# A change to a kernel

A Trainium2 kernel in Tile for eight cores. Each change is traced through the code before it is run; then its result is given, and at the end why.

## The inputs

From the reference program:

~~~python
kernel_name = 'mk_hybrid_d1_jaxref_r4_33d7ad'
~~~

The reference program's inputs, by name, type and shape, before any split over the cores:

~~~text
L0_attn_a_x: bfloat16 [8, 1024, 256]
L0_attn_a_wq: bfloat16 [256, 256]
L0_attn_a_bq: bfloat16 [256]
L0_attn_a_wk: bfloat16 [256, 256]
L0_attn_a_bk: bfloat16 [256]
L0_attn_a_wv: bfloat16 [256, 256]
L0_attn_a_bv: bfloat16 [256]
L0_attn_a_wo: bfloat16 [256, 256]
L0_attn_a_bo: bfloat16 [256]
L0_attn_a_w3d: bfloat16 [3, 256]
L0_attn_a_b3d: bfloat16 [3]
L0_attn_b_Wkqv: bfloat16 [16, 256, 48]
L0_attn_b_bkqv: bfloat16 [16, 48]
L0_ffn_W_r: bfloat16 [256, 256]
L0_ffn_W_k: bfloat16 [256, 256]
L0_ffn_W_v: bfloat16 [256, 256]
L0_ffn_mu_r: bfloat16 [256]
L0_ffn_mu_k: bfloat16 [256]
~~~

## The kernel

This version passes the check below.

~~~python
import concourse.bass as bass
import concourse.tile as tile
from concourse import mybir
F = mybir.ActivationFunctionType
A = mybir.AluOpType
AX = mybir.AxisListType
f32 = mybir.dt.float32
bf = mybir.dt.bfloat16
GROUPS = [list(range(8))]
EPS = 1e-5
LIMIT = 60.0
def input_shard_spec():
    return {"L0_attn_a_x": (("core_a", "core_b", "hbm"), None, None)}
class K:
    def __init__(self, tc, ins, outs):
        self.tc, self.nc, self.ins, self.outs = tc, tc.nc, ins, outs
    def dep(self, later, earlier, why="order"):
        self.tc.add_manual_dep(
            later.ins, earlier.ins.name,
            mybir.DependencyInfo(mybir.DependencyClass.NoSync, mybir.DependencyReason.DATA),
            reason=why)
    def cp(self, eng, out, in_):
        return self.nc.scalar.copy(out, in_) if eng == "a" else self.nc.vector.tensor_copy(out, in_)
    def load(self):
        nc, c, ins = self.nc, self.c, self.ins
        nc.scalar.preload_act_table_set("sqrt_and_others")
        x = ins["L0_attn_a_x"].rearrange("o (t p) d -> p (o t) d", p=128)
        self.x1 = c.tile([128, 8, 256], bf, name="x1")
        for b in range(4):
            nc.sync.dma_start(out=self.x1[:, 2 * b:2 * b + 2, :], in_=x[:, 2 * b:2 * b + 2, :])
        self.w3 = c.tile([3, 256], bf, name="w3")
        nc.gpsimd.dma_start(out=self.w3[:], in_=ins["L0_attn_a_w3d"][:, :])
        self.nat, self.cols = {}, {}
        def nat(n, key, eng):
            t = c.tile([128, 2, 256], bf, name="nat_" + n)
            eng.dma_start(out=t[:], in_=ins[key].rearrange("(c p) d -> p c d", p=128))
            self.nat[n] = t
        def col(n, key, eng):
            t = c.tile([128, 2], bf, name="col_" + n)
            eng.dma_start(out=t[:], in_=ins[key].rearrange("(c p) -> p c", p=128))
            self.cols[n] = t
        nat("wo", "L0_attn_a_wo", nc.scalar)
        nat("wv", "L0_attn_a_wv", nc.scalar)
        nat("wk", "L0_ffn_W_k", nc.scalar)
        nat("wr", "L0_ffn_W_r", nc.sync)
        nat("wz", "L0_ffn_W_v", nc.sync)
        col("muk", "L0_ffn_mu_k", nc.sync)
        col("mur", "L0_ffn_mu_r", nc.sync)
        col("bv", "L0_attn_a_bv", nc.sync)
        self.bo = c.tile([1, 256], bf, name="bo")
        nc.sync.dma_start(out=self.bo[:], in_=ins["L0_attn_a_bo"].rearrange("(o d) -> o d", o=1))
        self.wq_nat = c.tile([128, 2, 16, 48], bf, name="wq_nat")
        wsrc = ins["L0_attn_b_Wkqv"].rearrange("h (c p) f -> p c h f", p=128)
        for cc in range(2):
            nc.sync.dma_start(out=self.wq_nat[:, cc], in_=wsrc[:, cc])
        self.bk = c.tile([1, 16, 48], bf, name="bk")
        nc.sync.dma_start(out=self.bk[:], in_=ins["L0_attn_b_bkqv"].rearrange("(o h) f -> o h f", o=1))
    def consts(self):
        nc, c = self.nc, self.c
        self.ones = c.tile([128, 512], bf, name="ones")
        nc.vector.memset(self.ones[:], 1.0)
        idt = c.tile([128, 128], bf, name="idt")
        nc.vector.memset(idt[:], 1.0)
        nc.gpsimd.affine_select(idt[:], idt[:], pattern=[[1, 128]], compare_op=A.is_equal, fill=0.0,
                                base=0, channel_multiplier=-1)
        self.idt = idt
        self.mhalf = c.tile([128, 8], f32, name="mhalf")
        nc.vector.memset(self.mhalf[:], -0.5)
        self.negm = c.tile([128, 128], bf, name="negm")
        nc.vector.memset(self.negm[:], -1.0 / 256)
        self.RQ = c.tile([128, 8, 18], bf, name="RQ")
        self.RK = c.tile([128, 8, 18], bf, name="RK")
        nc.vector.memset(self.RQ[:], 1.0)
        nc.vector.memset(self.RK[:], 1.0)
        self.Vp = c.tile([128, 8, 257], bf, name="Vp")
        nc.vector.memset(self.Vp[:, :, 256:257], 1.0)
        self.rs1 = c.tile([128, 8], f32, name="rs1")
    def consts_late(self):
        nc, c = self.nc, self.c
        self.e0 = c.tile([128, 128], bf, name="e0")
        nc.gpsimd.memset(self.e0[:], 0.0)
        nc.gpsimd.memset(self.e0[0:1, :], 1.0)
        self.xnT = []
        for l in range(2):
            t = c.tile([128, 2, 1026], bf, name=f"xnT_f{l}")
            nc.gpsimd.memset(t[:, :, 0:2], 0.0)
            self.xnT.append(t)
        self.V = c.tile([128, 8, 16, 17], bf, name="V")
        nc.gpsimd.memset(self.V[:, :, :, 16:17], 1.0)
    def transposed(self, name):
        nc = self.nc
        src = self.nat[name]
        p = self.pm.tile([128, 2, 256], bf, tag="m", name="wT_ps")
        for dc in range(2):
            for cc in range(2):
                nc.tensor.transpose(p[:, cc, dc * 128:dc * 128 + 128], src[:, dc, cc * 128:cc * 128 + 128], self.idt[:])
        return p
    def weights_a(self):
        nc, c = self.nc, self.c
        p = self.pm.tile([128, 2, 4], bf, tag="m", name="w3_ps")
        for cc in range(2):
            nc.tensor.transpose(p[:, cc, 0:3], self.w3[:, cc * 128:cc * 128 + 128], self.idt[0:3, 0:3])
        w3T = c.tile([128, 2, 3], bf, name="w3T")
        nc.vector.tensor_copy(w3T[:], p[:, :, 0:3])
        p = self.pm.tile([128, 2, 3], f32, tag="m", name="w3c_ps")
        for cc in range(2):
            nc.tensor.matmul(p[:, cc, :], lhsT=self.idt[:], rhs=w3T[:, cc, :], start=True, stop=False)
            for c2 in range(2):
                nc.tensor.matmul(p[:, cc, :], lhsT=self.negm[:], rhs=w3T[:, c2, :], start=False, stop=c2 == 1)
        self.w3T = c.tile([128, 2, 3], bf, name="w3c")
        nc.vector.tensor_copy(self.w3T[:], p[:])
    def weights_vo1(self):
        nc, c = self.nc, self.c
        p = self.transposed("wo")
        self.woT = c.tile([128, 2, 256], bf, name="woT")
        nc.scalar.copy(self.woT[:], p[:])
    def weights_vo2(self):
        nc, c = self.nc, self.c
        woT = self.woT
        self.vo_ps = p = self.pm.tile([128, 2, 256], f32, tag="m", name="wvo_ps")
        for cc in range(2):
            for ec in range(2):
                nc.tensor.matmul(p[:, cc, :], lhsT=self.nat["wv"][:, ec, cc * 128:cc * 128 + 128], rhs=woT[:, ec, :],
                                 start=ec == 0, stop=ec == 1)
        self.wvo = c.tile([128, 2, 256], bf, name="wvo")
        nc.scalar.copy(self.wvo[:], p[:])
    def weights_vo3(self):
        nc, c = self.nc, self.c
        woT = self.woT
        for cc in range(2):
            p = self.pm.tile([128, 256], f32, tag="m", name="wvm_ps")
            nc.tensor.matmul(p[:], lhsT=self.idt[:], rhs=self.wvo[:, cc, :], start=True, stop=False)
            for c2 in range(2):
                nc.tensor.matmul(p[:], lhsT=self.negm[:], rhs=self.wvo[:, c2, :], start=False, stop=c2 == 1)
            if cc == 0:
                self.wvc = c.tile([128, 2, 256], bf, name="wvc")
            nc.scalar.copy(self.wvc[:, cc, :], p[:])
        pb = self.pm.tile([128, 256], f32, tag="m", name="ba_ps")
        bvb = c.tile([128, 2, 128], bf, name="bvb")
        nc.gpsimd.tensor_copy(bvb[:], self.cols["bv"][:, :, None].broadcast_to([128, 2, 128]))
        for ec in range(2):
            nc.tensor.matmul(pb[:], lhsT=bvb[:, ec, :], rhs=woT[:, ec, :], start=ec == 0, stop=False)
        nc.tensor.matmul(pb[:], lhsT=self.ones[0:1, 0:128], rhs=self.bo[:], start=False, stop=True)
        ba = c.tile([128, 256], f32, name="ba")
        nc.scalar.copy(ba[:], pb[:])
        self.ba = ba
    def x1bias(self, t):
        self.nc.gpsimd.tensor_tensor(self.x1b[:, t, :], self.x1[:, t, :], self.ba[:], A.add)
    def weights_ffn1(self, k):
        nc, c = self.nc, self.c
        n, mu = (("wk", "muk"), ("wr", "mur"))[k]
        m32 = c.tile([128, 2, 2], f32, name="mu_" + n)
        nc.gpsimd.tensor_copy(m32[:, 0, :], self.cols[mu][:])
        nc.gpsimd.tensor_scalar(m32[:, 1, :], self.cols[mu][:], -1.0, 1.0, A.mult, A.add)
        p = self.transposed(n)
        w = c.tile([128, 2, 2, 256], bf, name="fw_" + n)
        for s in range(2):
            for cc in range(2):
                nc.scalar.activation(w[:, s, cc, :], p[:, cc, :], F.Copy, scale=m32[:, s, cc:cc + 1])
        self.fw[n] = w
    def weights_ffn2(self):
        nc, c = self.nc, self.c
        p = self.transposed("wz")
        w = c.tile([128, 2, 256], bf, name="fw_wz")
        nc.scalar.activation(w[:], p[:], F.Copy, scale=0.5)
        self.fw["wz"] = w
    def weights_qkv(self):
        nc, c = self.nc, self.c
        self.wv_ = c.tile([128, 3, 2, 256], bf, name="wkqv")
        for f in range(3):
            for cc in range(2):
                nc.gpsimd.tensor_copy(self.wv_[:, f, cc].rearrange("p (h f) -> p h f", f=16),
                                      self.wq_nat[:, cc, :, 16 * f:16 * f + 16])
        self.bV = c.tile([128, 256], bf, name="bV")
        nc.gpsimd.memset(self.bV[:], 0.0)
        nc.gpsimd.tensor_copy(self.bV[0:1].rearrange("p (h f) -> p h f", f=16), self.bk[:, :, 32:48])
        bq = c.tile([1, 256], bf, name="bq")
        nc.gpsimd.tensor_copy(bq[:].rearrange("p (h f) -> p h f", f=16), self.bk[:, :, 16:32])
        pb = self.pm.tile([128, 2], f32, tag="m", name="bq_ps")
        for g in range(2):
            nc.tensor.matmul(pb[:, g:g + 1], lhsT=bq[:, 128 * g:128 * g + 128], rhs=self.e0[0:1, 0:1], start=True, stop=True)
        self.bQ = c.tile([128, 2], f32, name="bQ")
        nc.vector.tensor_scalar(self.bQ[:], pb[:], 0.25, None, A.mult)
    def head_masks(self):
        nc, c = self.nc, self.c
        ind = c.tile([128, 8], bf, name="ind")
        nc.gpsimd.memset(ind[:], 1.0)
        nc.gpsimd.affine_select(ind[:], ind[:], pattern=[[-16, 8]], compare_op=A.is_ge, fill=0.0, base=0,
                                channel_multiplier=1)
        nc.gpsimd.affine_select(ind[:], ind[:], pattern=[[16, 8]], compare_op=A.is_ge, fill=0.0, base=15,
                                channel_multiplier=-1)
        self.ind = ind
        self.ind4 = c.tile([128, 4], bf, name="ind4")
        nc.gpsimd.tensor_tensor(self.ind4[:], ind[:, 0:4], ind[:, 4:8], A.add)
    def head_masks2(self):
        nc, c = self.nc, self.c
        self.hm4 = c.tile([128, 4, 256], bf, name="hm4")
        nc.vector.tensor_copy(self.hm4[:], self.ind4[:, :, None].broadcast_to([128, 4, 256]))
    def head_masks3(self):
        nc, c = self.nc, self.c
        self.hm = c.tile([128, 8, 256], bf, name="hm")
        self.dep(nc.gpsimd.tensor_copy(self.hm[:], self.ind[:, :, None].broadcast_to([128, 8, 256])), self.lastpow)
    def clear_q(self, g, h):
        m = self.nc.gpsimd.memset(self.QT[:, g, h:h + 2, 256:512], 0.0)
        self.dep(m, self.gate)
    def stats(self, x, nt, rs=None):
        nc, w = self.nc, self.w
        st = w.tile([128, 2, 6], f32, tag="st", name="st")
        mv = w.tile([128, 2, 2], f32, tag="mv", name="mv")
        if rs is None:
            rs = w.tile([128, 2], f32, tag="rs", name="rs")
        ve = w.tile([128, 2], f32, tag="ve", name="ve")
        for t in range(nt):
            nc.vector.bn_stats(st[:, t, :], x[t])
        for t in range(nt):
            nc.vector.bn_aggr(mv[:, t, :], st[:, t, :])
        nc.vector.tensor_scalar(ve[:, 0:nt], mv[:, 0:nt, 1], EPS, None, A.add)
        self.lastpow = nc.gpsimd.tensor_tensor(rs[:, 0:nt], ve[:, 0:nt], self.mhalf[:, 0:nt], A.pow)
        return mv, rs
    def rawT(self, b):
        nc = self.nc
        p = self.pm.tile([128, 2, 256], bf, tag="m", name="xT_ps")
        for t in range(2):
            for cc in range(2):
                nc.tensor.transpose(p[:, cc, t * 128:t * 128 + 128], self.x1[:, 2 * b + t, cc * 128:cc * 128 + 128], self.idt[:])
        self.cp("a", self.aT[:, :, 256 * b:256 * b + 256], p[:])
    def pos(self):
        nc, w = self.nc, self.w
        nt = 8
        p = self.pm.tile([128, nt, 3], f32, tag="m", name="pos_ps")
        for t in range(nt):
            for cc in range(2):
                a = 128 * t
                nc.tensor.matmul(p[:, t, :], lhsT=self.aT[:, cc, a:a + 128], rhs=self.w3T[:, cc], start=cc == 0, stop=cc == 1)
        Q, R = self.RQ, self.RK
        Qv = Q[:, :, 0:12].rearrange("p t (a b j) -> p t a b j", a=2, b=2)
        Rv = R[:, :, 0:12].rearrange("p t (a b j) -> p t b a j", a=2, b=2)
        pr = w.tile([128, nt, 3], f32, tag="pr", name="pr")
        nc.vector.tensor_tensor(pr[:], p[:], self.rs1[:, :, None].broadcast_to([128, nt, 3]), A.mult)
        pb = pr[:, :, None, :].broadcast_to([128, nt, 2, 3])
        pt = w.tile([128, nt, 3], f32, tag="ptl", name="ptl")
        pq = w.tile([128, nt, 3], f32, tag="pq", name="pq")
        sv = w.tile([128, nt, 1], f32, tag="sv", name="sv")
        sr = w.tile([128, nt, 1], f32, tag="sr", name="sr")
        nc.vector.tensor_copy(Qv[:, :, 0], pb)
        nc.vector.tensor_tensor(Qv[:, :, 1], pb, Qv[:, :, 0], A.subtract)
        nc.vector.tensor_tensor(pt[:], Qv[:, :, 0, 0], Qv[:, :, 1, 0], A.add)
        nc.vector.tensor_scalar(Rv[:, :, 0], Qv[:, :, 0], -2.0, None, A.mult)
        nc.vector.tensor_tensor(pq[:], pt[:], pt[:], A.mult)
        nc.vector.tensor_scalar(Rv[:, :, 1], Qv[:, :, 1], -2.0, None, A.mult)
        nc.vector.reduce_sum(sv[:], pq[:], axis=AX.X)
        nc.vector.tensor_copy(Q[:, :, 12:13], sv[:])
        nc.vector.tensor_tensor(sr[:], sv[:], Q[:, :, 12:13], A.subtract)
        nc.vector.tensor_copy(Q[:, :, 13:14], sr[:])
        nc.vector.tensor_tensor(Q[:, :, 14:15], sr[:], Q[:, :, 13:14], A.subtract)
        nc.vector.tensor_copy(R[:, :, 15:18], Q[:, :, 12:15])
    def posT(self, b):
        nc = self.nc
        ps = self.pm.tile([18, 2, 256], bf, tag="m", name="posT_ps")
        for t in range(2):
            i = 2 * b + t
            nc.tensor.transpose(ps[:, 0, 128 * t:128 * t + 128], self.RQ[:, i], self.idt[:])
            nc.tensor.transpose(ps[:, 1, 128 * t:128 * t + 128], self.RK[:, i], self.idt[:])
        self.cp("d" if b % 2 == 0 else "a", self.RT[:, :, 256 * b:256 * b + 256], ps[:])
    def g_vproj(self, b, e):
        nc = self.nc
        p = self.pm.tile([128, 2, 256], f32, tag="m", name="vp_ps")
        for t in range(2):
            for cc in range(2):
                nc.tensor.matmul(p[:, t, :], lhsT=self.aT[:, cc, 256 * b + 128 * t:256 * b + 128 * t + 128],
                                 rhs=self.wvc[:, cc, :], start=cc == 0, stop=cc == 1)
        yield 1024, 0
        for t in range(2):
            i = 2 * b + t
            if e == "a":
                nc.scalar.activation(self.Vp[:, i, 0:256], p[:, t, :], F.Copy, scale=self.rs1[:, i:i + 1])
            else:
                nc.vector.tensor_scalar(self.Vp[:, i, 0:256], p[:, t, :], self.rs1[:, i:i + 1], None, A.mult)
        self.E(e, 662, 528)
    def dist(self, b):
        nc, w = self.nc, self.w
        n = 512 * b + 384
        d = self.c.tile([128, n], f32, name=f"dist{b}")
        out = []
        blocks = [(j, 256 * b, 256, 256 * j) for j in range(2 * b + 1)] + [(2 * b + 1, 256 * b + 128, 128, 256 * (2 * b + 1))]
        for lo in range(0, n, 1024):
            hi = min(n, lo + 1024)
            s = self.ps.tile([128, 1024], f32, tag="sc", name="sq_ps")
            for (j, q0, nq, off) in blocks:
                if lo <= off < hi:
                    nc.tensor.matmul(s[:, off - lo:off - lo + nq], lhsT=self.RT[:, 1, 128 * j:128 * j + 128],
                                     rhs=self.RT[:, 0, q0:q0 + nq], start=True, stop=True)
            nc.vector.tensor_scalar(d[:, lo:hi], s[:, 0:hi - lo], 0.0, None, A.max)
            out.append(nc.scalar.activation(d[:, lo:hi], d[:, lo:hi], F.Sqrt))
        self.d[b] = d
        return out
    def expa(self, b):
        nc = self.nc
        n = 512 * b + 384
        P = self.c.tile([128, n], bf, name=f"Pa{b}")
        out = [nc.scalar.activation(P[:], self.d[b][:], F.Exp, scale=-0.25)]
        for t in range(2):
            off = 256 * (2 * b) if t == 0 else 256 * (2 * b + 1)
            self.gate = nc.gpsimd.affine_select(P[:, off:off + 128], P[:, off:off + 128], pattern=[[1, 128]], compare_op=A.is_ge,
                                    fill=0.0, base=0, channel_multiplier=-1)
        self.Pa[b] = P
        return out
    def g_ava(self, i0, nt):
        nc, w = self.nc, self.w
        for i in range(i0, i0 + nt):
            b, t = i // 2, i % 2
            P = self.Pa[b]
            o = self.pm.tile([128, 257], f32, tag="m", name="oa_ps")
            for j in range(i + 1):
                off = 256 * j + 128 * t if j <= 2 * b else 256 * j
                nc.tensor.matmul(o[:], lhsT=P[:, off:off + 128], rhs=self.Vp[:, j, :], start=j == 0, stop=j == i)
                if j % 3 == 2 and j < i:
                    yield 768, 0
            yield 257 * (i % 3 + 1), 0
            rd = w.tile([128, 1], f32, tag="rd", name="rd")
            nc.vector.reciprocal(rd[:], o[:, 256:257])
            nc.vector.scalar_tensor_tensor(self.x2[:, i, :], o[:, 0:256], rd[:], self.x1b[:, i, :], A.mult, A.add)
            self.D(620)
    def D(self, ns, after=0.0):
        self.tD = max(self.tD, self.pe + 100, after) + ns + 50
        return self.tD
    def C(self, ns, after=0.0):
        self.tA = max(self.tA, self.pe + 120, after) + ns
        return self.tA
    def E(self, eng, d, a):
        return (self.C(a) if eng == "a" else self.D(d)) + 120
    def g_ln(self, x, nt, dst, e):
        ms = self.stats(x, nt)
        yield 0, self.D(480 * nt + 200) + 600 + 160 * nt
        nc, w = self.nc, self.w
        mv, rs = ms
        p = self.pm.tile([128, 2, 256], bf, tag="m", name="lnT_ps")
        xns = []
        for t in range(nt):
            xn = w.tile([128, 256], bf, tag="xn", name="xn")
            nc.vector.tensor_scalar(xn[:], x[t], mv[:, t, 0:1], rs[:, t:t + 1], A.subtract, A.mult)
            xns.append(xn)
        yield 0, self.D(256 * nt) + 100
        for t in range(nt):
            for cc in range(2):
                nc.tensor.transpose(p[:, cc, t * 128:t * 128 + 128], xns[t][:, cc * 128:cc * 128 + 128], self.idt[:])
        yield 256 * nt, 0
        self.cp(e, dst, p[:, :, 0:nt * 128])
        yield 0, self.E(e, 198 + 66 * nt, 478)
    def g_ffn(self, l, xin, xout, i0, nt, e):
        nc, w = self.nc, self.w
        T = self.xnT[l]
        n = nt * 128
        t0 = 2 + 128 * i0
        yield from self.g_ln([xin[:, i0 + t, :] for t in range(nt)], nt, T[:, :, t0:t0 + n], e)
        while self.shifted[l, "in"] < i0:
            yield 0, self.pe + 100
        self.shifted[l, "in"] = i0 + nt
        pk = self.pm.tile([128, 2, 256], f32, tag="m", name="k_ps")
        q = 0
        for m in range(2):
            for s in range(2):
                for cc in range(2):
                    nc.tensor.matmul(pk[:, m, 0:n], lhsT=self.fw["wk"][:, s, cc, 128 * m:128 * m + 128],
                                     rhs=T[:, cc, t0 - s:t0 - s + n], start=(s == 0 and cc == 0), stop=(s == 1 and cc == 1))
                    q += n
                    if q >= 768:
                        yield q, 0
                        q = 0
        kr = w.tile([128, 2, n], bf, tag="kr", name="kr")
        if e == "a":
            nc.scalar.activation(kr[:], pk[:, :, 0:n], F.Relu)
            r0 = self.C(51 + 0.833 * 2 * n)
        else:
            nc.vector.tensor_scalar(kr[:], pk[:, :, 0:n], 0.0, None, A.max)
        k2 = w.tile([128, 2, n], bf, tag="k2", name="k2")
        if e == "a" and nt == 1:
            nc.scalar.activation(k2[:], kr[:], F.Square)
            rk = self.C(264) + 200
        else:
            nc.vector.tensor_tensor(k2[:], kr[:], kr[:], A.mult)
            rk = self.D(335, r0 + 120 if e == "a" else self.D(598)) + 100
        pr = self.pm.tile([128, 2, 256], f32, tag="m", name="r_ps")
        for t in range(nt):
            for s in range(2):
                for cc in range(2):
                    a = t0 - s + 128 * t
                    nc.tensor.matmul(pr[:, t, :], lhsT=T[:, cc, a:a + 128], rhs=self.fw["wr"][:, s, cc, :],
                                     start=(s == 0 and cc == 0), stop=(s == 1 and cc == 1))
                    q += 256
                    if q >= 768:
                        yield q, 0
                        q = 0
        yield q, 0
        th = w.tile([128, nt, 256], bf, tag="th", name="th")
        act = nc.scalar.activation(th[:], pr[:, 0:nt, :], F.Tanh, scale=0.5)
        if l == 0:
            self.later.append(act)
        rt = self.C(478)
        yield 0, rk
        pv = self.pm.tile([128, 2, 256], f32, tag="m", name="v_ps")
        for t in range(nt):
            for m in range(2):
                nc.tensor.matmul(pv[:, t, :], lhsT=k2[:, m, 128 * t:128 * t + 128], rhs=self.fw["wz"][:, m, :],
                                 start=m == 0, stop=m == 1)
            yield 512, 0
        u = w.tile([128, nt, 256], bf, tag="u", name="u")
        nc.vector.scalar_tensor_tensor(u[:], th[:], 1.0, pv[:, 0:nt, :], A.add, A.mult)
        nc.vector.tensor_tensor(xout, u[:], xin[:, i0:i0 + nt, :], A.add)
        self.D(300 * nt + 168 * nt + 100, rt + 100)
    def g_qkv(self, i0, nt, e):
        nc = self.nc
        n = 128 * nt
        sl = slice(128 * i0, 128 * i0 + n)
        yield from self.g_ln([self.x3[:, i0 + t, :] for t in range(nt)], nt, self.bT[:, :, sl], e)
        wk, wq, wv = self.wv_[:, 0], self.wv_[:, 1], self.wv_[:, 2]
        pq = self.pm.tile([128, 2, 256], f32, tag="m", name="qq_ps")
        for g in range(2):
            for cc in range(2):
                nc.tensor.matmul(pq[:, g, 0:n], lhsT=wq[:, cc, 128 * g:128 * g + 128], rhs=self.bT[:, cc, sl],
                                 start=cc == 0, stop=cc == 1)
            yield 2 * n, 0
        q = self.qall[:, :, sl]
        for g in range(2):
            if e == "a" and g == 1:
                nc.scalar.activation(q[:, g, :], pq[:, g, 0:n], F.Identity, bias=self.bQ[:, g:g + 1], scale=0.25)
            else:
                nc.vector.tensor_scalar(q[:, g, :], pq[:, g, 0:n], 0.25, self.bQ[:, g:g + 1], A.mult, A.add)
        rq = self.D(2 * n + 130)
        s4 = slice(128 * (i0 - 4), 128 * (i0 - 4) + n)
        if i0 < 4:
            for g in range(2):
                nc.vector.tensor_tensor(self.QT4[:, g, :, sl], q[:, g][:, None, :].broadcast_to([128, 4, n]), self.hm4[:, :, 0:n], A.mult)
                rq = self.D(2.15 * n + 60)
        elif i0 < 6:
            for g in range(2):
                nc.vector.tensor_tensor(self.QT[:, g, :, s4], q[:, g][:, None, :].broadcast_to([128, 8, n]), self.hm[:, :, 0:n], A.mult)
                rq = self.D(4.3 * n + 60)
        else:
            for h in range(8):
                rows = slice(16 * h, 16 * h + 16)
                nc.sync.dma_start(out=self.QT[rows, :, h, s4], in_=q[rows, :, :])
            rq += 5500
        pk = self.pm.tile([128, 2, 256], f32, tag="m", name="kk_ps")
        for g in range(2):
            for cc in range(2):
                nc.tensor.matmul(pk[:, g, 0:n], lhsT=wk[:, cc, 128 * g:128 * g + 128], rhs=self.bT[:, cc, sl],
                                 start=cc == 0, stop=cc == 1)
            yield 2 * n, 0
        self.cp(e, self.KT[:, :, sl], pk[:, :, 0:n])
        rq = max(rq, self.E(e, 300 * nt, 51 + 214 * nt))
        p = self.pm.tile([128, 2, 256], f32, tag="m", name="vv_ps")
        for t in range(nt):
            a = 128 * (i0 + t)
            for cc in range(2):
                nc.tensor.matmul(p[:, t, :], lhsT=self.bT[:, cc, a:a + 128], rhs=wv[:, cc, :], start=cc == 0, stop=False)
            nc.tensor.matmul(p[:, t, :], lhsT=self.e0[:], rhs=self.bV[:], start=False, stop=True)
            yield 768, 0
        self.cp(e, self.V[:, i0:i0 + nt, :, 0:16], p[:, 0:nt].rearrange("p t (h f) -> p t h f", f=16))
        yield 0, max(rq, self.E(e, 300 * nt, 51 + 214 * nt)) + 100
    def g_layer1(self, i0, nt, e):
        b = i0 // 2
        if i0 % 2 == 0:
            yield from self.g_vproj(b, e)
            if b not in self.Pa:
                self.later.extend(self.expa(b))
            if b == 0:
                self.later.extend(self.expa(1) + self.expa(2))
                self.C(2107)
                self.weights_ffn1(1)
                self.weights_ffn2()
                self.run_pe(1024, 1024)
                self.C(1910)
            yield 0, self.C(430 * (b + 1)) + 850
            if b:
                self.x1bias(2 * b)
                self.x1bias(2 * b + 1)
        while any(k not in self.Pa for k in range(b + 1)):
            yield 0, self.pe + 100
        yield from self.g_ava(i0, nt)
        if i0 in (2, 4):
            for h in range(0, 8, 2):
                self.clear_q(i0 // 2 - 1, h)
        yield from self.g_ffn(0, self.x2, self.x3[:, i0:i0 + nt, :], i0, nt, e)
        if i0 == 2:
            self.head_masks3()
        yield from self.g_qkv(i0, nt, e)
        self.done.update(range(i0, i0 + nt))
    def steps(self):
        out = []
        for i in range(8):
            for g in range(2):
                for jj in range(i + 1):
                    out.append((i, i if jj == 0 else jj - 1, g))
        return out
    def score(self, st, rowtiled):
        i, j, g = st
        nc = self.nc
        qs, ks = slice(128 * i, 128 * i + 128), slice(128 * j, 128 * j + 128)
        s = self.ps.tile([128, 2, 512], f32, tag="sc", name="s_ps")
        if i >= 4:
            qs = slice(128 * (i - 4), 128 * (i - 4) + 128)
        if rowtiled or i < 4:
            for m in range(2):
                rows = slice(64 * m, 64 * m + 64)
                q = self.QT4[rows, g, :, qs] if i < 4 else self.QT[rows, g, 4 * m:4 * m + 4, qs]
                nc.tensor.matmul(s[:, m, :], lhsT=self.KT[rows, g, ks], rhs=q,
                                 start=True, stop=True, tile_position=(64 * m, 0))
            self.run_pe(0, 512, 535)
        else:
            for m in range(2):
                nc.tensor.matmul(s[:, m, :], lhsT=self.KT[:, g, ks], rhs=self.QT[:, g, 4 * m:4 * m + 4, qs],
                                 start=True, stop=True)
            self.run_pe(1024, 1024)
        return s
    def expb(self, st, s):
        i, j, g = st
        nc = self.nc
        p = self.pp.tile([128, 8, 128], bf, tag="p", name="p")
        nc.scalar.activation(p[:].rearrange("p h q -> p (h q)"), s[:].rearrange("p m n -> p (m n)"), F.Exp)
        if j == i:
            nc.gpsimd.affine_select(p[:], p[:], pattern=[[0, 8], [1, 128]], compare_op=A.is_ge, fill=0.0, base=0,
                                    channel_multiplier=-1)
        return p
    def avb(self, st, p):
        i, j, g = st
        nc, w = self.nc, self.w
        if self.avcnt.get(i, 0) == 0:
            self.av = self.pa.tile([128, 16, 17], f32, tag="av", name="av")
        n = self.avcnt.get(i, 0)
        self.avcnt[i] = n + 1
        total = 2 * (i + 1)
        av = self.av
        for q in range(8):
            h = 8 * g + q
            nc.tensor.matmul(av[:, h, :], lhsT=p[:, q, :], rhs=self.V[:, j, h, :],
                             start=n == 0 and q == 0, stop=n == total - 1 and q == 7, skip_group_check=True)
        if n == total - 1:
            rd = w.tile([128, 16], f32, tag="rdb", name="rdb")
            nc.vector.reciprocal(rd[:], av[:, :, 16])
            o = w.tile([128, 256], bf, tag="ob", name="ob")
            nc.vector.tensor_tensor(o[:].rearrange("p (h f) -> p h f", f=16), av[:, :, 0:16],
                                    rd[:, :, None].broadcast_to([128, 16, 16]), A.mult)
            nc.vector.tensor_tensor(self.x4[:, i, :], o[:], self.x3[:, i, :], A.add)
            self.D(1000)
            self.tiles_done.add(i)
    def g_out(self, cc, k, i0, nt):
        yield from self.g_ffn(1, self.x4, self.x5[k][:], i0, nt, "d")
        self.gather(cc, k, i0, nt)
    def run_pe(self, cols, count, ns=0.0):
        t0 = self.pe
        self.hist = [x for x in self.hist if x[0] > t0 - 3413]
        warm = sum(x[1] for x in self.hist) >= 3100
        self.pe += cols * (0.52 if warm else 0.84) + ns * (0.62 if warm else 1.0)
        self.hist.append((self.pe, count))
    def count(self):
        return sum(x[1] for x in self.hist if x[0] > self.pe - 3413)
    def dummy(self, out=None):
        if out is None:
            if self.fill is None:
                self.fill = self.ps.tile([128, 256], f32, tag="sc", name="fill")
            out = self.fill[:]
        self.nc.tensor.matmul(out, lhsT=self.idt[:], rhs=self.x1[:, 0, :], start=True, stop=True)
        self.run_pe(256, 256)
    def main(self, cc):
        self.done, self.tiles_done, self.avcnt, self.fill = set(), set(), {}, None
        steps = self.steps()
        self.pe = self.tA = self.tD = 0.0
        self.hist = []
        self.shifted = {(0, "in"): 0, (1, "in"): 0}
        work = [[self.g_layer1(i0, nt, "a" if i0 < 4 else "d"), 0.0, k]
                for k, (i0, nt) in enumerate(((0, 1), (1, 1), (2, 2), (4, 2), (6, 2)))]
        outs = list(enumerate(self.chunks))
        pend = []
        free = [0.0, 0.0]
        nexts = 0
        self.nb = 0
        while work or nexts < len(steps) or pend or outs:
            while outs and all(t in self.tiles_done for t in range(outs[0][1][0], sum(outs[0][1]))):
                k, (i0, nt) = outs.pop(0)
                work.append([self.g_out(cc, k, i0, nt), self.pe, 10 + k])
            cand = []
            if nexts < len(steps) and steps[nexts][0] in self.done:
                cand.append((free[0], 0, None))
            if pend:
                cand.append((min(x[0] for x in pend), 1, None))
            for it in work[:4]:
                cand.append((it[1], 2 + it[2], it))
            ready = [x for x in cand if x[0] <= self.pe]
            if not ready:
                t = min(x[0] for x in cand)
                if nexts == 0 and t - self.pe > 120 and self.count() < 3900:
                    self.dummy()
                else:
                    self.pe = t
                continue
            _, kind, it = min(ready, key=lambda x: x[1])
            if kind == 0:
                st = steps[nexts]
                nexts += 1
                if 7 in self.done:
                    if self.nb < 8:
                        self.bound_piece(self.nb)
                    elif self.nb == 8:
                        self.bound()
                    elif self.nb == 10:
                        self.bound_send(cc)
                    self.nb += 1
                if nexts == len(steps) - 4:
                    self.bound_read()
                sc = self.score(st, self.count() > 4000)
                self.tA = max(self.tA, self.pe + 150) + 904
                free = [free[1], self.tA + 120]
                p = self.expb(st, sc)
                pend.append([self.tA + (1300 if st[0] == st[1] else 120), st, p])
            elif kind == 1:
                x = min(pend, key=lambda x: x[0])
                pend.remove(x)
                self.avb(x[1], x[2])
                self.run_pe(0, 136, 230)
            else:
                try:
                    cols, after = next(it[0])
                    if cols:
                        self.run_pe(cols, cols)
                    it[1] = after
                except StopIteration:
                    work.remove(it)
        loads, (self.unsafe,) = self.nc.values_load_multi_w_load_instructions(self.fi[0:1, 0:1], min_val=0, max_val=128)
        for x in loads:
            if x.ins.engine == mybir.EngineType.SP:
                self.dep(x, self.stored)
    def bound_piece(self, k):
        nc = self.nc
        src, sl = (self.qall, self.KT)[k // 4], slice(256 * (k % 4), 256 * (k % 4) + 256)
        nc.vector.reduce_max(self.mx[:, k // 4, :, k % 4:k % 4 + 1], src[:, :, sl], axis=AX.X, apply_absolute_value=True)
    def bound(self):
        nc, w = self.nc, self.w
        m = w.tile([128, 2, 2, 1], f32, tag="mxa", name="mxa")
        nc.vector.reduce_max(m[:], self.mx[:], axis=AX.X)
        pr = w.tile([128, 2], bf, tag="mxp", name="mxp")
        nc.vector.tensor_tensor(pr[:], m[:, 0, :, 0], m[:, 1, :, 0], A.mult)
        self.mxp = pr
        self.bd = self.c.tile([128, 8, 16], bf, name="bd")
        self.dep(nc.gpsimd.tensor_copy(self.bd[:], self.hm[:, :, 0:16]), self.lastpow)
    def bound_send(self, cc):
        nc, w = self.nc, self.w
        p = self.pm.tile([128, 2], f32, tag="m", name="bnd_ps")
        nc.tensor.matmul(p[:], lhsT=self.bd[:].rearrange("p h f -> p (h f)"), rhs=self.mxp[:], start=True, stop=True)
        nc.vector.tensor_scalar(self.flag[:], p[:], LIMIT, None, A.is_gt)
        recv = cc.sems[len(self.chunks)]
        inc = cc.remote_dma_broadcast_einops(self.flags[:], self.flag[:], remote_sem=recv, repeat="R p f -> S p R f")
        cc.wait_inc(recv, inc, acquire=[self.flags[:]])
    def bound_read(self):
        nc, c = self.nc, self.c
        p = self.pm.tile([1, 16], f32, tag="m", name="flg_ps")
        nc.tensor.matmul(p[:], lhsT=self.ones[:, 0:1], rhs=self.flags[:].rearrange("p r f -> p (r f)"), start=True, stop=True)
        f = c.tile([1, 1], f32, name="flg")
        nc.vector.reduce_max(f[:], p[:], axis=AX.X)
        self.fi = c.tile([1, 1], mybir.dt.int32, name="fi")
        nc.vector.tensor_copy(self.fi[:], f[:])
    def safe_tile(self, i):
        nc, w = self.nc, self.w
        n = 128 * i + 128
        av = self.pa.tile([128, 16, 17], f32, tag="av", name="avs")
        for h in range(16):
            g, hh = h // 8, h % 8
            s = self.ps.tile([128, 1024], f32, tag="sc", name="ss_ps")
            for lo in range(0, n, 512):
                hi = min(n, lo + 512)
                if i < 4:
                    m = hh // 4
                    rows = slice(64 * m, 64 * m + 64)
                    nc.tensor.matmul(s[:, lo:hi], lhsT=self.QT4[rows, g, hh % 4, 128 * i:n], rhs=self.KT[rows, g, lo:hi],
                                     start=True, stop=True, tile_position=(64 * m, 0))
                else:
                    nc.tensor.matmul(s[:, lo:hi], lhsT=self.QT[:, g, hh, 128 * (i - 4):n - 512], rhs=self.KT[:, g, lo:hi],
                                     start=True, stop=True)
            sb = self.d[3]
            nc.vector.tensor_copy(sb[:, 0:n], s[:, 0:n])
            nc.gpsimd.affine_select(sb[:, 128 * i:n], sb[:, 128 * i:n], pattern=[[-1, 128]], compare_op=A.is_ge,
                                    fill=-3e38, base=0, channel_multiplier=1)
            m = w.tile([128, 1], f32, tag="sm", name="sm")
            nc.vector.reduce_max(m[:], sb[:, 0:n], axis=AX.X, negate=True)
            pb = self.Pa[3]
            nc.scalar.activation(pb[:, 0:n], sb[:, 0:n], F.Exp, bias=m[:])
            pt = self.pm.tile([128, 1024], bf, tag="m", name="spT_ps")
            for j in range(i + 1):
                nc.tensor.transpose(pt[:, 128 * j:128 * j + 128], pb[:, 128 * j:128 * j + 128], self.idt[:])
            pT = self.Pa[2]
            nc.scalar.copy(pT[:, 0:n], pt[:, 0:n])
            for j in range(i + 1):
                nc.tensor.matmul(av[:, h, :], lhsT=pT[:, 128 * j:128 * j + 128], rhs=self.V[:, j, h, :],
                                 start=h == 0 and j == 0, stop=h == 15 and j == i, skip_group_check=True)
        rd = w.tile([128, 16], f32, tag="rdb", name="rds")
        nc.vector.reciprocal(rd[:], av[:, :, 16])
        o = w.tile([128, 256], bf, tag="ob", name="os")
        nc.vector.tensor_tensor(o[:].rearrange("p (h f) -> p h f", f=16), av[:, :, 0:16],
                                rd[:, :, None].broadcast_to([128, 16, 16]), A.mult)
        nc.vector.tensor_tensor(self.x4[:, i, :], o[:], self.x3[:, i, :], A.add)
    def safe(self):
        nc, tc = self.nc, self.tc
        self.shifted[1, "in"] = 0
        for i in range(8):
            self.safe_tile(i)
        with tc.collective(replica_groups=GROUPS, shared_outs=[self.again[:]], sems=1) as cc:
            for b in range(4):
                for _ in self.g_ffn(1, self.x4, self.x5s[:, 2 * b:2 * b + 2, :], 2 * b, 2, "d"):
                    pass
            inc = cc.remote_dma_broadcast_einops(self.again[:], self.x5s[:].rearrange("p t d -> p (t d)"),
                                                 remote_sem=cc.sems[0], repeat="R p f -> S p R f")
            cc.wait_inc(cc.sems[0], inc, acquire=[self.again[:]])
            o = self.outs[0].rearrange("b (t p) d -> p b t d", p=128)
            for t in range(8):
                nc.sync.dma_start(out=o[:, :, t, :], in_=self.again[:, :, 256 * t:256 * t + 256])
    def gather(self, cc, idx, i0, nt):
        nc = self.nc
        recv = cc.sems[idx]
        ev = self.every[idx]
        x5 = self.x5[idx]
        inc = cc.remote_dma_broadcast_einops(ev[:], x5[:].rearrange("p t d -> p (t d)"), remote_sem=recv,
                                             repeat="R p f -> S p R f")
        cc.wait_inc(recv, inc, acquire=[ev[:]])
        o = self.outs[0].rearrange("b (t p) d -> p b t d", p=128)
        for t in range(nt):
            self.stored = nc.sync.dma_start(out=o[:, :, i0 + t, :], in_=ev[:, :, 256 * t:256 * t + 256])
    def run(self):
        tc, nc = self.tc, self.nc
        with tc.tile_pool(name="c", bufs=1) as self.c, tc.tile_pool(name="w", bufs=3) as self.w, \
                tc.tile_pool(name="pp", bufs=4) as self.pp, \
                tc.tile_pool(name="ps", bufs=2, space=bass.MemoryType.PSUM) as self.ps, \
                tc.tile_pool(name="pa", bufs=1, space=bass.MemoryType.PSUM) as self.pa, \
                tc.tile_pool(name="pm", bufs=3, space=bass.MemoryType.PSUM) as self.pm:
            c = self.c
            self.load()
            self.consts()
            self.aT = c.tile([128, 2, 1024], bf, name="aT")
            self.bT = c.tile([128, 2, 1024], bf, name="bT")
            self.RT = c.tile([18, 2, 1024], bf, name="RT")
            self.x1b = c.tile([128, 8, 256], bf, name="x1b")
            self.x2 = self.x1b
            self.x3 = c.tile([128, 8, 256], bf, name="x3")
            self.x4 = c.tile([128, 8, 256], bf, name="x4")
            self.KT = c.tile([128, 2, 1024], bf, name="KT")
            self.QT = c.tile([128, 2, 8, 512], bf, name="QT")
            self.QT4 = c.tile([128, 2, 4, 512], bf, name="QT4")
            self.d, self.Pa, self.fw = {}, {}, {}
            self.chunks = chunks = [(0, 2), (2, 2), (4, 2), (6, 1), (7, 1)]
            self.x5 = [c.tile([128, nt, 256], bf, name=f"x5_{k}") for k, (_, nt) in enumerate(chunks)]
            self.qall = c.tile([128, 2, 1024], bf, name="qall")
            self.mx = c.tile([128, 2, 2, 4], f32, name="mx")
            self.flag = c.tile([128, 2], bf, name="flag")
            self.flags = c.tile([128, 8, 2], bf, name="flags")
            self.x5s = self.x1
            self.again = nc.dram_tensor("again", [128, 8, 2048], bf)
            self.every = [c.tile([128, 8, nt * 256], bf, name=f"every{k}") for k, (_, nt) in enumerate(chunks)]
            sqs = []
            xs = [[self.x1[:, 2 * b + t, :] for t in range(2)] for b in range(4)]
            rs = [self.rs1[:, 2 * b:2 * b + 2] for b in range(4)]
            with tc.manual_schedule():
                fill = self.ps.tile([128, 512], f32, tag="sc", name="fill0")
                def dummies(n):
                    for _ in range(n):
                        nc.tensor.matmul(fill[:], lhsT=self.ones[:, 0:128], rhs=self.ones[:], start=True, stop=True)
                dummies(4)
                self.stats(xs[0], 2, rs[0])
                self.rawT(0)
                self.rawT(1)
                self.stats(xs[1], 2, rs[1])
                self.weights_a()
                self.rawT(2)
                self.rawT(3)
                for b in range(2, 4):
                    self.stats(xs[b], 2, rs[b])
                self.head_masks()
                self.pos()
                self.weights_vo1()
                dummies(2)
                self.weights_vo2()
                self.weights_ffn1(0)
                self.weights_vo3()
                dummies(2)
                for b in range(4):
                    self.posT(b)
                self.consts_late()
                self.x1bias(0)
                self.x1bias(1)
                for b in range(4):
                    sqs += self.dist(b)
                self.head_masks2()
                self.weights_qkv()
            self.later = []
            E = mybir.EngineType
            with tc.collective(replica_groups=GROUPS, shared_outs=[e[:] for e in self.every] + [self.flags[:]],
                               sems=len(chunks) + 1) as cc:
                with tc.manual_schedule(engines={E.PE, E.Activation}):
                    self.main(cc)
                for t in self.later:
                    for q in sqs:
                        self.dep(t, q)
            with tc.If(self.unsafe > 0):
                self.safe()
def kernel(tc, ins, outs):
    K(tc, ins, outs).run()
~~~

## The check

Each version is built for the chip and then run in the instruction-level simulator with its race detector on. The run must end, and the outputs must be finite and agree with the reference within bounds. A version can fail by a data race, a semaphore race, a deadlock, NaN or inf, wrong values, a read of memory that it has not written, or a refusal by the build. The simulator fills memory that was never written with NaN and refuses most reads of bytes that still belong to an earlier tile. Tile gives a tile its slot at its first write; tiles of one tag take their slots in the order in which the code first writes them, while other ready work may be reordered; a deadlock over slots is found when the kernel is built.

## Change 1, to the kernel above

~~~diff
--- before.py
+++ after.py
@@ -337,7 +337,7 @@
         p = self.pm.tile([128, 2, 256], bf, tag="m", name="lnT_ps")
         xns = []
         for t in range(nt):
-            xn = w.tile([128, 256], bf, tag="xn", name="xn")
+            xn = w.tile([128, 256], bf, tag="xn", name="xn", bufs=8)
             nc.vector.tensor_scalar(xn[:], x[t], mv[:, t, 0:1], rs[:, t:t + 1], A.subtract, A.mult)
             xns.append(xn)
         yield 0, self.D(256 * nt) + 100
@@ -793,7 +793,7 @@
             E = mybir.EngineType
             with tc.collective(replica_groups=GROUPS, shared_outs=[e[:] for e in self.every] + [self.flags[:]],
                                sems=len(chunks) + 1) as cc:
-                with tc.manual_schedule(engines={E.PE, E.Activation}):
+                with tc.manual_schedule(engines={E.PE, E.Activation, E.DVE}):
                     self.main(cc)
                 for t in self.later:
                     for q in sqs:
~~~

### Trace

1. Hunk 1: the `xn` tile in `g_ln`, bf16 [128, 256] (512 bytes per partition), goes from the pool's 3 slots to 8. Hunk 2: `main(cc)` now fixes the order of DVE as well as PE and Activation. No shape, index, PSUM bank or explicit semaphore changes.

2. Space. `xn` grows from 1536 to 4096 bytes, so by 2560. Largest tiles: `every` 32768, `dist` 18432, `QT` 16384, `Pa` 9216, `QT4` 8192; with the other constants about 176,000. Pool `w` is about 20,000 with the new slots, `pp` 8192. The total is near 205,000 of the roughly 212,992 usable bytes that the Trainium skill's SBUF page gives. Closed with about 8 KB over.

3. What can a fixed DVE order break? A data edge points from earlier code to later code, so three engines in code order cannot form a cycle from data alone. A slot edge can point forward: a tile's first write may wait for an older tile's reader that is coded later. Each tag written or read by DVE across a `yield` needs checking.

4. `xn`. `g_ln` writes up to two tiles, executes `yield 0, self.D(256 * nt) + 100`, and only then issues the transposes. Two generators with `nt` = 2 in that gap hold four tiles. With three slots the fourth write on DVE would wait for transposes further along the PE code. `work[:4]` admits at most four generators, so at most 4 x 2 = 8 tiles are held. Eight slots cover the worst case.

5. `mv`, `rs`: three slots each, held from `stats` to the `tensor_scalar` writing `xn`, across one yield. Could a fourth `stats` come first? First trips by the code's clock: k=0 runs vproj and yields until about 6800. k=1 runs `g_ava(1,1)`, then `stats` near 2150, waking near 4410. k=2 and k=3 run vproj and sleep until about 8190 and 9480. k=1 therefore writes its `xn`, releasing its pair, before k=0 reaches `stats` near 7100. Three remaining generators fit three slots.

6. Later trips of `mv`: k=4, the `g_out` generators, and the second `stats` of each layer generator, called from `g_qkv`. Four would have to sit in the same window of roughly 1.5 µs; chunks enter only as `tiles_done` grows, with scores between them. The full schedule is not evaluated here, so this is unlikely rather than excluded.

7. `st` and `ve` are written and consumed within one `stats` call (`ve` by the GpSimd pow). `rd`, `u`, `rdb`, `ob` and `kr` are consumed in the step that writes them. Their waits point backwards.

8. `k2`, `th`: three slots, held from the square and the Tanh to `pv` and `u`, across `yield 0, rk`. A fourth holder needs four generators between the square and `pv`. Within a layer, `while self.shifted[l, "in"] < i0` serialises entry, and a lower k wins whenever it is ready. Again improbable.

9. PSUM tag `m`, three slots. Every first write in `main` is on PE, which was already in order. A generator holds such a tile across a yield only at `yield n, 0`, unfinished on PE or with its reader still uncoded. Does the DVE order add a cycle? If three tiles had PE writes outstanding when a fourth began, PE alone would block, and the starting version passes. `lnT_ps`, and a `pv` or `o` whose writes are complete, could still await a DVE reader coded later. That needs three nested preemptions inside short bursts, since such a generator is immediately ready. Remote, not impossible.

10. `av` has one slot: the last `avb` of tile i codes its DVE readers before tile i+1 writes. `sc` in `main` is read by Activation. Both point backwards.

11. GpSimd stays free: `x1bias`, the pow, `head_masks3` and `clear_q` depend on earlier code, as do `self.dep(m, self.gate)` and `lastpow`. The `later` edges to `sqs` join Activation to earlier Activation. `bound_read` has DVE wait on PE, which waits on `flags`; the send precedes it in code.

12. Races and values: no access loses an edge, since Tile still tracks the dependencies and derives its waits. The arithmetic is unchanged, and no new operand appears.

13. Weighing: the only credible fault is a slot deadlock under the fixed DVE order. The riskiest place is `xn`, closed by `bufs=8` against `work[:4]`; the remainder is a fourth `mv`/`rs` or `k2` holder, which the traced trips do not produce. The forecast is a pass.

Verdict before the run: it passes the check (chance of passing: 73 in 100).

### Result

The version passed the check.

## Why change 1 passed

A near version deadlocked:

~~~text
concourse.bass_interp.DeadlockException: Deadlock detected!
Tile xn_1205 (needed by I-1206, InstTensorScalarPtr from kernel.py::341) is waiting for a slot of tag 'xn' (without tag= or offset=, a tile's tag is its name) of pool 'w' (bufs=3); all of that tag's slots are held by xn_1198, xn_1200, xn_1203.
Tile lnT_ps_1197 (needed by I-1272, InstMatmult from kernel.py::346) is waiting for a slot of tag 'm' of pool 'pm' (bufs=3); all of that tag's slots are held by kk_ps_1245, qq_ps_1228, vv_ps_1264.
If the tiles on a line above must be live at the same time, raise bufs= for their tag or give some of them another tag.
[cut]
~~~

From that version to this one:

~~~diff
--- before.py
+++ after.py
@@ -338,5 +338,5 @@
         xns = []
         for t in range(nt):
-            xn = w.tile([128, 256], bf, tag="xn", name="xn")
+            xn = w.tile([128, 256], bf, tag="xn", name="xn", bufs=8)
             nc.vector.tensor_scalar(xn[:], x[t], mv[:, t, 0:1], rs[:, t:t + 1], A.subtract, A.mult)
             xns.append(xn)
~~~

The riskiest edit adds `E.DVE` to `manual_schedule`, which makes DVE follow code order. `g_ln` writes its `xn` tiles on DVE, yields at `yield 0, self.D(256 * nt) + 100`, and only afterwards codes the transposes that free them.

The near version has the same fixed order with three `xn` slots, and its message shows the cycle. xn_1205 cannot be written because xn_1198, xn_1200 and xn_1203 hold every slot. Freeing the older tiles needs PE transposes, and I-1272, which writes lnT_ps_1197, waits for tag `m`, held by `qq_ps`, `kk_ps` and `vv_ps`. Those tiles are drained at least partly by DVE (`q[:, g, :]` for g = 0 always), and their numbers are above 1206, so those DVE readers are coded after I-1206 and stand behind it in DVE's fixed order.

`bufs=8` breaks it. `work[:4]` lets at most four generators be suspended, each holding at most two `xn` tiles, so 4 x 2 = 8 and no DVE write has to wait for a transpose coded later. In the starting kernel DVE was outside `engines={E.PE, E.Activation}`, so Tile could move ready DVE readers ahead. The deciding rule, that a tile takes its slot at first write in code order, is stated with the check. The message confirms the slot wait.

On a chip. No chip run of this version is shown, and a pass in the simulator leaves that open.

The trace in hindsight. The forecast was right, and step 4 decided it: four held tiles against three slots, at most eight against eight. It left out the second half of the cycle, the `m` tiles whose DVE readers queue behind the blocked `xn` write.

Step 6 has a false number: "roughly 1.5 µs" fits nt = 1 at the least (100 + 680 + 50 + 600 + 160 = 1590 ns), but k=4 has nt = 2, giving at least 100 + 1160 + 50 + 600 + 320 = 2230 ns.

Step 5 leaves out the second `stats` of k=1, called from `g_qkv`. Step 8 names one yield, but `k2` is also held across the `yield q, 0` of the `r_ps` matmuls, and `th` across `yield 512, 0`. Step 9's list of `m` tiles that can await a DVE reader leaves out `qq_ps`, `kk_ps` and `vv_ps`, the three that the near version's message names. Steps 6, 8 and 9 rest on likelihood, not a traced schedule. The pass settles their open doubts about `mv`, `k2` and `m` for this build. The space total of step 2 recounts correctly.

To carry over. When an engine is added to a fixed schedule over interleaved generators, count for each tag how many tiles that engine can write before their releasing reads are coded, and give the tag that many slots. Follow any wait through the PSUM tags that the same engine drains.
